# A change to a kernel

A Trainium2 kernel in raw Bass. Each change is traced through the code before it is run; then its result is given, and at the end why.

## The inputs

From the reference program:

~~~python
kernel_name = 'mk_prb_d1_jaxref_r4_10bb3b'
~~~

The reference program's inputs, by name, type and shape:

~~~text
L0_attn_x: float32 [1, 4096, 256]
L0_attn_W_in: float32 [256, 768]
L0_attn_b_in: float32 [768]
L0_attn_k0: float32 [1, 256, 128]
L0_attn_k1: float32 [1, 256, 128]
L0_attn_gamma: float32 [256]
L0_attn_beta: float32 [256]
L0_attn_W_out: float32 [256, 256]
L0_attn_b_out: float32 [256]
L0_ffn_w_gate: int32 [768, 256]
L0_ffn_w_up: int32 [768, 256]
L0_ffn_w_down: int32 [256, 768]
~~~

## The kernel

This version passes the check below. Parts that the changes do not touch are left out, as marked.

~~~python
from contextlib import ExitStack
import concourse.bass as bass
from concourse import mybir
P = 128
ALU = mybir.AluOpType
ACT = mybir.ActivationFunctionType
F32 = mybir.dt.float32
F16 = mybir.dt.float16
BF16 = mybir.dt.bfloat16
I32 = mybir.dt.int32
U32 = mybir.dt.uint32
AX = mybir.AxisListType
def hyena_ffn_kernel(nc, x, W_in, b_in, k0, k1, gamma, beta, W_out, b_out, w_gate, w_up, w_down, out):
    T, D = x.shape[1], x.shape[2]
    K = k0.shape[2]
    H = w_gate.shape[0]
    NB = T // P
    KD = D // P
    HB = H // P
    CG = 16
    CH = CG // 2
# ... lines 22 to 28 stand in the diff
    CHUNK = 512
    TPC = CHUNK // P
    NCHUNK = T // CHUNK
    STEPS = NCHUNK * HB
    SG = STEPS // NG
    PAIRS = 3 * HB // 2
    W = 2 * K
    PER_V = D * 2 * W
# ... lines 37 to 41 left out
    KTOP = 2.0 ** 8
# ... lines 43 to 47 left out
    taps_seq = nc.dram_tensor("taps_seq", [2 * PER_V + K], F16, kind="Internal").ap()
    with ExitStack() as ctx:
        def sb(name, shape, dt=F32):
            return ctx.enter_context(nc.sbuf_tensor(name, shape, dt))
        def sem(name):
            return ctx.enter_context(nc.semaphore(name))
        def bank(name):
            return ctx.enter_context(nc.psum_tensor(name, [P, 512], F32))
        res = sb("res", [P, NB, D])
        xT = sb("xT", [P, 4, T], F16)
        x1y2 = sb("x1y2", [P, D, NB])
# ... lines 59 to 61 left out
        wq = sb("wq", [P, 2, KD, 3 * D], F16)
# ... lines 63 to 69 left out
        bias = sb("bias", [P, 3 * D])
        bout = sb("bout", [P, D])
        ident32 = sb("ident32", [P, P])
        stats = sb("stats", [P, 8, 6])
        mv = sb("mv", [P, NB, 2])
        lns = sb("lns", [P, 8, NB])
        minus_half = sb("minus_half", [P, 8])
        gb = sb("gb", [P, 2, KD])
        gnorm = sb("gnorm", [P, 4, KD])
        ones = sb("ones", [P, P])
        pmw = sb("pmw", [P, P])
        dgm = sb("dgm", [P, P])
        kmax = sb("kmax", [P, 2, KD, 2])
# ... lines 83 to 87 left out
        r1, r2, r1p, nmr, ls0, r2r = (lns[:, i, :] for i in range(6))
        y1f = ybuf[:, 0:2 * D].rearrange("p (c b) -> p c b", b=NB)
        y1hl = ybuf[:, 2 * D:4 * D].bitcast(F16).rearrange("p (e c b) -> p e c b", e=2, b=NB)
        xn = ybuf[:, :].rearrange("p (r d) -> p r d", d=D)
# ... lines 92 to 101 left out
        win = borrow("b0", band_flat[0], KD * 3 * D).rearrange("p (k n) -> p k n", k=KD)
        wgm = borrow("b0", band_flat[0], KD * 3 * D).rearrange("p (k n) -> p k n", k=KD)
        tsq = borrow("b0", band_flat[0], 3 * D)
        gu_int = borrow("b1", band_flat[1], 2 * HB * D).bitcast(I32).rearrange("p (u d) -> p u d", d=D)
        kin = borrow("b1", band_flat[1], KD * 2 * K).rearrange("p (h v t) -> p h v t", h=KD, v=2)
        wsq = borrow("x0", vx_flat[0], KD * 3 * D // 2).bitcast(BF16).rearrange("p (k n) -> p k n", k=KD)
        bbc = borrow("x0", vx_flat[0], KD * P).rearrange("p (k n) -> p k n", k=KD)
        kpd = sgh[:, :, :].rearrange("p a t -> p (a t)").bitcast(F16).rearrange("p (h v e w) -> p h v e w", h=KD, v=2, e=2)
        wd_int = borrow("x1", vx_flat[1], KD * H).bitcast(I32).rearrange("p (a h) -> p a h", a=KD)
        unit_f = borrow("x1", vx_flat[1], 2 * D).rearrange("p (r d) -> p r d", r=2)
        bin_row = borrow("h0", vhl_flat[0], 3 * D)
        scl = borrow("h1", vhl_flat[1], 3 * D)
# ... lines 114 to 121 left out
        bank_c = [bank(f"bank_c{i}") for i in range(2)]
# ... lines 123 to 128 left out
        x_loaded = [sem(f"x_loaded{i}") for i in range(NBATCH)]
        win_loaded, gb_loaded, bin_loaded, bout_loaded = sem("win_loaded"), sem("gb_loaded"), sem("bin_loaded"), sem("bout_loaded")
        k_loaded, wout_loaded, int_loaded = sem("k_loaded"), sem("wout_loaded"), sem("int_loaded")
        consts_ready = sem("consts_ready")
        dve_chain, pool_chain = sem("dve_chain"), sem("pool_chain")
# ... lines 134 to 146 stand in the diff
        proj_mm, proj_ev, vx_ready, vh_ready, vl_ready = (
            sem("proj_mm"), sem("proj_ev"), sem("vx_ready"), sem("vh_ready"), sem("vl_ready"))
        res_ready, bout_added = sem("res_ready"), sem("bout_added")
        band_loaded = [[sem(f"band_loaded{v}{h}") for h in range(2)] for v in range(2)]
        conv_mm = [sem(f"conv_mm{i}") for i in range(2)]
        lo_copied, c_added, y1_ready, y1h_ready, y1l_ready, y2_ready, ymax_ready = (
            sem("lo_copied"), sem("c_added"), sem("y1_ready"), sem("y1h_ready"), sem("y1l_ready"), sem("y2_ready"), sem("ymax_ready"))
        gate_mm, up_mm, sg_ready, h_ready, hh_ready, hl_ready, down_mm, folded = (
            sem("gate_mm"), sem("up_mm"), sem("sg_ready"), sem("h_ready"), sem("hh_ready"), sem("hl_ready"),
            sem("down_mm"), sem("folded"))
        wo_max, wo_tp, wo_rm, wo_all, wo_ready = sem("wo_max"), sem("wo_tp"), sem("wo_rm"), sem("wo_all"), sem("wo_ready")
        st_ready, ysc_ready, y_tp, yh_ready, yl_ready, out_mm, out_ready = (
            sem("st_ready"), sem("ysc_ready"), sem("y_tp"), sem("yh_ready"), sem("yl_ready"), sem("out_mm"), sem("out_ready"))
        out_stored = sem("out_stored")
# ... lines 161 to 165 left out
        def col(ap, i):
            return ap[:, i:i + 1]
# ... lines 168 to 172 left out
        def pair_dst(q, e):
            if q < HB:
                return wgu[:, e, :, 2 * q * P:2 * (q + 1) * P]
            j = q - HB
            return wd[:, e, 2 * j:2 * j + 2, :]
        def batch_of(b):
            return max(m for m in range(NBATCH) if CUTS[m] <= b)
        def banks_of(G):
            return None if G >= NG - 2 else NPB * (G // 2 + 1) + 2 * (G % 2)
# ... lines 182 to 197 stand in the diff
            for h in range(KD):
                for v in range(2):
                    dst = bass.AP(taps_seq.tensor, taps_seq.offset + v * PER_V + h * P * 2 * W, [[2 * W, P], [1, 2 * W]])
                    sp.dma_start(dst, kpd[:, h, v, :, :].rearrange("p e w -> p (e w)")).then_inc(kpad_stored, 16)
            tail = bass.AP(taps_seq.tensor, taps_seq.offset + 2 * PER_V, [[K, 1], [1, K]])
            sp.dma_start(tail, kpd[0:1, 0, 0, 0, 0:K]).then_inc(kpad_stored, 16)
            sp.wait_ge(kpad_stored, 16 * 5)
            for G in range(NG):
# ... lines 206 to 212 stand in the diff
                            sp.wait_ge(conv_mm[v], 2 * (G - 1) + h + 1)
                        src = bass.AP(taps_seq.tensor, taps_seq.offset + v * PER_V + (G * CG + h * CH) * 2 * W, [[1, P], [1, CH * 2 * W]])
                        sp.dma_start(bands[:, v, h * CH:(h + 1) * CH, :, :].rearrange("p c e w -> p (c e w)"), src).then_inc(band_loaded[v][h], 16)
            SB = 4
            for i in range(NB // SB):
                sp.wait_ge(out_ready, SB * i + SB)
                sp.dma_start(out_v[:, SB * i:SB * (i + 1), :], res[:, SB * i:SB * (i + 1), :]).then_inc(out_stored, 16)
            sp.wait_ge(out_stored, 16 * (NB // SB))
        @block.tensor
        def _(pe):
# ... lines 223 to 225 left out
            pe.wait_ge(wsq_ready, 2)
            for i in range(2):
                for k in range(KD):
# ... lines 229 to 248 stand in the diff
                    for k in range(KD):
                        last = mm(o, xr[:, b % 4, 2 * e + k, :], wq[:, f, k, D:2 * D], n == 0, n == 5)
                        n += 1
                last.then_inc(x1_mm, 1)
            def project(n, b):
                r = n // NPB
# ... lines 255 to 262 left out
            def transpose_pair(q):
                pe.wait_ge(unit_ready, q + 1)
                if q > 0:
                    pe.wait_ge(unit_l, q)
                for k in range(2):
                    for r in range(2):
                        last = nc.tensor.transpose(w_bank[:, (2 * k + r) * P:(2 * k + r + 1) * P], unit_f[:, r, k * P:(k + 1) * P], ident32[:, :])
                last.then_inc(unit_tp, 1)
            def beta_weights():
                pe.wait_ge(bbc_ready, 1)
                for i in range(2):
                    for k in range(KD):
                        last = mm(bank_p[i][:, 0:half], bbc[:, k, :], win[:, k, i * half:(i + 1) * half], k == 0, k == KD - 1)
                last.then_inc(beta_mm, 1)
            def scale_columns():
                pe.wait_ge(scl_ready, 1)
                for i in range(6):
                    last = mm(w_bank[:, i:i + 1], scl[:, i * P:(i + 1) * P], ident32[:, 0:1], True, True)
                last.then_inc(sdg_mm, 1)
# ... lines 282 to 302 stand in the diff
                    if p % PB == 0 and p // PB >= 2:
                        pe.wait_ge(proj_ev, p // PB - 1)
# ... lines 305 to 312 stand in the diff
                terms = [(0, 0), (1, 0)] + ([(0, 1)] if general else [])
                if i < 8:
                    o, u, free, done = ((bank_g, h, sg_ready, gate_mm), (bank_u, HB + h, h_ready, up_mm))[i // 4]
# ... lines 316 to 326 left out
            def down_part(n, i, general):
                h = n % HB
                if i == 0:
                    pe.wait_ge(hh_ready, n + 1)
                    pe.wait_ge(hl_ready, n + 1)
                    if h == 0 and n > 0:
                        pe.wait_ge(folded, 2 * (n // HB))
# ... lines 334 to 362 left out
            def conv_channel(G, v, i):
                r, g = divmod(G, 2)
                if i % CH == 0:
                    pe.wait_ge(band_loaded[v][i // CH], 16 * (G + 1))
                if v == 0 and i == 0:
                    if g == 0:
# ... lines 369 to 375 stand in the diff
                half_unit = 4 * G + 2 * v + i // CH
                if i % CH == 0 and half_unit >= 2:
                    pe.wait_ge(c_added, half_unit - 1)
                src = vhl[:, r % 2, :, g * CG + i, :] if v == 0 else y1hl[:, :, i, :]
                o = bank_c[i // CH][:, (i % CH) * 2 * NB:(i % CH + 1) * 2 * NB].rearrange("p (e b) -> p e b", e=2)
# ... lines 381 to 388 left out
            def find_wo_max():
                pe.wait_ge(proj_ev, NPB * NR - 1)
                pe.wait_ge(wo_max, 1)
                nc.tensor.transpose(bank_p[0][:, 0:P], pmw[:, :], ident32[:, :]).then_inc(wo_tp, 1)
            def spread_wo_max():
# ... lines 394 to 403 stand in the diff
                    if G == 0:
                        ffn_step(0, general)
# ... lines 406 to 408 left out
                    if G == NG - 2:
                        spread_wo_max()
                    project_beside(banks_of(G), SG * G + 1, general)
                    if G < NG - 1:
                        convolve_beside(G, 1, SG * G + 2, general)
                    else:
                        convolve(G, 1)
                        ffn_step(SG * G + 2, general)
# ... lines 417 to 425 stand in the diff
                body(True)
            with pe.Else():
# ... lines 428 to 450 left out
            pe.wait_ge(y2_ready, 2 * NG)
            for b in range(NB + 2):
                if b < NB:
                    transpose_y(b)
                if b >= 2:
                    project_out(b - 2)
# ... lines 457 to 463 stand in the diff
            ):
                act.dma_start(dst, src).then_inc(s, 16)
            act.wait_ge(consts_ready, 1)
            nc.scalar.activation(cst[:, 20:21], minus_half[:, 0:1], ACT.Silu)
            act.wait_ge(gnorm_ready, 1)
            act.wait_ge(win_loaded, 16)
            for k in range(KD):
                nc.scalar.activation(wsq[:, k, :], win[:, k, :], ACT.Square, scale=gnorm[:, 0, k:k + 1]).then_inc(wsq_ready, 1)
            def normalise(b):
                if b in CUTS:
# ... lines 474 to 480 stand in the diff
                               x_bank[b % 3][:, 0:D].rearrange("p (k t) -> p k t", k=KD)).then_inc(xh_ready, 1)
            def reverse_x(b):
                act.wait_ge(xl_ready, b + 1)
# ... lines 484 to 489 stand in the diff
                nc.scalar.copy(vhl[:, r % 2, 0, :, PB * m:PB * (m + 1)], vx[:, r % 2, 0, :, PB * m:PB * (m + 1)]).then_inc(vh_ready, 1)
            def round_pair(q):
                act.wait_ge(unit_tp, q + 1)
# ... lines 493 to 513 stand in the diff
                    act.wait_ge(hl_ready, n - 1)
                nc.scalar.activation(sgh[:, n % 2, :], bank_g[:, :], ACT.Silu, scale=c(C_GS)).then_inc(sg_ready, 1)
# ... lines 516 to 526 left out
            def round_y1(G):
# ... lines 528 to 530 left out
                nc.scalar.activation(y1hl[:, 0, :, :], y1f[:, :, :], ACT.Copy, scale=Y1_SCALE).then_inc(y1h_ready, 1)
            act.wait_ge(ffn_consts, 1)
# ... lines 533 to 553 left out
            def scale_y(b):
                if b >= 4:
                    act.wait_ge(y_tp, b - 3)
                nc.scalar.activation(ysc[:, b % 4, :], x1y2[:, :, b:b + 1].rearrange("p c o -> p (c o)"), ACT.Copy,
                                     scale=col(st[:, 0, :], b)).then_inc(ysc_ready, 1)
# ... lines 559 to 571 left out
        def _(dve):
            chain = [0]
            def link(ins):
                chain[0] += 1
                ins.then_inc(dve_chain, 1)
                dve.wait_ge(dve_chain, chain[0])
            def power_of_two(dst, src, scale):
                link(nc.vector.tensor_scalar(dst, src, TINY, None, ALU.max))
# ... lines 580 to 609 stand in the diff
                blocks = slice(PB * m, PB * (m + 1))
                r2b = bass.AP(r2.tensor, r2.offset + PB * m, [r2.ap[0], [0, 2 * CR], [1, PB]])
                nc.vector.tensor_tensor(vx[:, r % 2, :, :, blocks].rearrange("p i c b -> p (i c) b"),
                                        bank_p[n % 2][:, :].rearrange("p (b c) -> p c b", b=PB), r2b, ALU.mult).then_inc(proj_ev, 1)
            def split_pair(q):
                dve.wait_ge(unit_h, q + 1)
                nc.vector.tensor_tensor(pair_dst(q, 1), w_bank[:, :].rearrange("p (k t) -> p k t", k=2), pair_dst(q, 0),
                                        ALU.subtract).then_inc(unit_l, 1)
            def column_scales():
                dve.wait_ge(norm_mm, 1)
                for i in range(2):
                    cols = slice(i * half, (i + 1) * half)
                    last = nc.vector.scalar_tensor_tensor(out=tsq[:, cols], in0=bank_c[i][:, 0:half], scalar=4.0 * D,
                                                          in1=tsq[:, cols], op0=ALU.mult, op1=ALU.add)
                link(last)
# ... lines 625 to 637 stand in the diff
                    cols = slice(i * half, (i + 1) * half)
                    last = nc.vector.tensor_tensor(bin_row[:, cols], bank_p[i][:, 0:half], bin_row[:, cols], ALU.add)
                last.then_inc(bin_ready, 1)
            def ffn_constants():
# ... lines 642 to 650 left out
                link(power_of_two(c(C_HS), c(C_T), TOP))
                link(nc.vector.reciprocal(c(C_FS), c(C_HS)))
                link(nc.vector.tensor_tensor(c(C_FS), c(C_FS), c(C_REC + 1), ALU.mult))
                link(nc.vector.tensor_tensor(c(C_FS), c(C_FS), c(C_REC + 2), ALU.mult))
# ... lines 655 to 661 stand in the diff
            link(nc.vector.tensor_tensor(gnorm[:, 3, :], gnorm[:, 0, :], gnorm[:, 1, :], ALU.max))
            nc.vector.scalar_tensor_tensor(out=gnorm[:, 0, :], in0=gnorm[:, 2, :], scalar=0.5, in1=gnorm[:, 3, :],
                                           op0=ALU.mult, op1=ALU.add).then_inc(gnorm_ready, 1)
            dve.wait_ge(consts_ready, 1)
# ... lines 666 to 708 stand in the diff
                nc.vector.scalar_tensor_tensor(out=sgh[:, n % 2, :], in0=bank_u[:, :], scalar=c(C_HS), in1=sgh[:, n % 2, :],
                                               op0=ALU.mult, op1=ALU.mult).then_inc(h_ready, 1)
            def split_h(n):
                dve.wait_ge(hh_ready, n + 1)
                nc.vector.tensor_tensor(hhl[:, n % 3, 1, :], sgh[:, n % 2, :], hhl[:, n % 3, 0, :], ALU.subtract).then_inc(hl_ready, 1)
            def fold(chunk):
                dve.wait_ge(down_mm, HB * (chunk + 1))
                dve.wait_ge(bout_added, TPC * (chunk + 1))
                for a in range(2):
                    tiles = res[:, TPC * chunk + 2 * a:TPC * chunk + 2 * a + 2, :].rearrange("p b d -> p (b d)")
                    nc.vector.scalar_tensor_tensor(out=tiles, in0=bank_d[a][:, :], scalar=c(C_FS), in1=tiles,
                                                   op0=ALU.mult, op1=ALU.add).then_inc(folded, 1)
            def add_halves(G, v, h):
# ... lines 722 to 725 left out
                nc.vector.tensor_tensor(y1f[:, h * CH:(h + 1) * CH, :], o[:, 0, :, :], conv_lo[:, h, :, :], ALU.add).then_inc(c_added, 1)
# ... lines 727 to 734 left out
            def output_weights():
# ... lines 736 to 745 left out
                nc.vector.tensor_reduce(pmw[:, 0:1], wout[:, :, :].rearrange("p k n -> p (k n)"), AX.X, ALU.max,
                                        apply_absolute_value=True).then_inc(wo_max, 1)
# ... lines 748 to 816 left out
        def _(pool):
            chain = [0]
            def link(ins):
                chain[0] += 1
                ins.then_inc(pool_chain, 1)
                pool.wait_ge(pool_chain, chain[0])
# ... lines 823 to 831 left out
                                         pattern=[[1, P]], channel_multiplier=1))
            nc.gpsimd.memset(kpd[:, :, :, :, :].rearrange("p h v e w -> p (h v e w)").bitcast(F32), 0.0).then_inc(consts_ready, 1)
# ... lines 834 to 849 stand in the diff
                tile = vx[:, r % 2, :, :, PB * m:PB * (m + 1)]
                row = bias[:, :]
                off = bass.AP(row.tensor, row.offset + r * CR, [row.ap[0], [2 * D, 2], [1, CR], [0, PB]])
                nc.gpsimd.tensor_tensor(tile, tile, off, ALU.add).then_inc(vx_ready, 1)
            def split_v(n):
                r, m = divmod(n, NPB)
                blocks = slice(PB * m, PB * (m + 1))
                pool.wait_ge(vh_ready, n + 1)
                nc.gpsimd.tensor_tensor(vhl[:, r % 2, 1, :, blocks], vx[:, r % 2, 0, :, blocks], vhl[:, r % 2, 0, :, blocks],
                                        ALU.subtract).then_inc(vl_ready, 1)
            def pair(q):
                src, s = pair_src(q)
# ... lines 862 to 910 stand in the diff
                r, g = divmod(G, 2)
                pool.wait_ge(c_added, 4 * G + 2 + h + 1)
                nc.gpsimd.tensor_tensor(x1y2[:, G * CG + h * CH:G * CG + (h + 1) * CH, :], y1f[:, h * CH:(h + 1) * CH, :],
                                        vx[:, r % 2, 1, g * CG + h * CH:g * CG + (h + 1) * CH, :], ALU.mult).then_inc(y2_ready, 1)
            for G in range(NG):
# ... lines 916 to 920 left out
                if banks_of(G) is not None:
                    add_bias(banks_of(G))
                    split_v(banks_of(G))
                    add_bias(banks_of(G) + 1)
# ... lines 925 to 930 stand in the diff
    import numpy as np
    import concourse.bacc as bacc
# ... lines 933 to 943 left out
~~~

## The check

Each version is built for the chip and then run in the instruction-level simulator with its race detector on. The run must end, and the outputs must be finite and agree with the reference within bounds. A version can fail by a data race, a semaphore race, a deadlock, NaN or inf, wrong values, a read of memory that it has not written, or a refusal by the build. The simulator fills memory that was never written with NaN and refuses most reads of bytes that still belong to an earlier tile.

## Change 1, to the kernel above

~~~diff
--- before.py
+++ after.py
@@ -22,7 +22,11 @@
     NG = D // CG
     CR = 32
     NR = D // CR
-    CUTS = (0, 4, 12, 20, 28, NB)
+    CUTS = (0, 4, 8, 16, 24, NB)
+    LAG = 8
+    NA = 20
+    JA = 6
+    PAIR0 = 20
     NBATCH = len(CUTS) - 1
     PB = 8
     NPB = NB // PB
@@ -134,13 +138,14 @@
         gnorm_ready, wsq_ready, norm_mm = sem("gnorm_ready"), sem("wsq_ready"), sem("norm_mm")
         bbc_ready, beta_mm, bin_ready = sem("bbc_ready"), sem("beta_mm"), sem("bin_ready")
         scl_ready, wgs_ready, wqh_ready, wql_ready, bias_ready = (
-            sem("scl_ready"), sem("wgs_ready"), sem("wqh_ready"), sem("wql_ready"), sem("bias_ready"))
+            sem("scl_ready"), [sem(f"wgs_ready{k}") for k in range(2)], sem("wqh_ready"), [sem(f"wql_ready{k}") for k in range(2)],
+            sem("bias_ready"))
         kscale_ready, kpad_ready, kpad_stored = sem("kscale_ready"), sem("kpad_ready"), sem("kpad_stored")
         sdg_mm, sdg_ready = sem("sdg_mm"), sem("sdg_ready")
         stats_ready, r_ready, r2_ready, r2r_ready = sem("stats_ready"), sem("r_ready"), sem("r2_ready"), sem("r2r_ready")
-        xn_ready, x_tp, xh_ready, xl_ready, xr_ready = (
-            sem("xn_ready"), sem("x_tp"), sem("xh_ready"), sem("xl_ready"), sem("xr_ready"))
-        x1_mm, x1_ready = sem("x1_mm"), sem("x1_ready")
+        xna_ready, xnp_ready, x_tp, xh_ready, xl_ready, xr_ready = (
+            sem("xna_ready"), sem("xnp_ready"), sem("x_tp"), sem("xh_ready"), sem("xl_ready"), sem("xr_ready"))
+        x1_mm, x1a_ready, x1v_ready, x1_biased = sem("x1_mm"), sem("x1a_ready"), sem("x1v_ready"), sem("x1_biased")
         pm_ready, pm_tp, rm_ready, max_mm = sem("pm_ready"), sem("pm_tp"), sem("rm_ready"), sem("max_mm")
         ffn_consts = sem("ffn_consts")
         unit_ready, unit_tp, unit_h, unit_l = sem("unit_ready"), sem("unit_tp"), sem("unit_h"), sem("unit_l")
@@ -182,16 +187,21 @@
         block = ctx.enter_context(nc.Block())
         @block.sync
         def _(sp):
-            for m in range(NBATCH):
+            def load_x(m):
                 s = slice(CUTS[m], CUTS[m + 1])
                 sp.dma_start(res[:, s, :], x_v[:, s, :]).then_inc(x_loaded[m], 16)
-                if m == 1:
-                    for h in range(KD):
-                        sp.dma_start(kin[:, h, 0, :], k0[0, h * P:(h + 1) * P, :]).then_inc(k_loaded, 16)
-                        sp.dma_start(kin[:, h, 1, :], k1[0, h * P:(h + 1) * P, :]).then_inc(k_loaded, 16)
+            load_x(0)
+            sp.dma_start(win[:, :, :], W_in.rearrange("(k p) n -> p k n", p=P)).then_inc(win_loaded, 16)
+            load_x(1)
+            load_x(2)
+            for h in range(KD):
+                sp.dma_start(kin[:, h, 0, :], k0[0, h * P:(h + 1) * P, :]).then_inc(k_loaded, 16)
+                sp.dma_start(kin[:, h, 1, :], k1[0, h * P:(h + 1) * P, :]).then_inc(k_loaded, 16)
             sp.dma_start(gu_int[:, 0:HB, :], w_gate.rearrange("(u p) d -> p u d", p=P)).then_inc(int_loaded, 16)
+            load_x(3)
             sp.dma_start(gu_int[:, HB:2 * HB, :], w_up.rearrange("(u p) d -> p u d", p=P)).then_inc(int_loaded, 16)
             sp.dma_start(wd_int[:, :, :], w_down.rearrange("(a p) h -> p a h", p=P)).then_inc(int_loaded, 16)
+            load_x(4)
             sp.dma_start(bout[:, :], bass.AP(b_out.tensor, b_out.offset, [[0, P], [1, D]])).then_inc(bout_loaded, 16)
             sp.dma_start(wout[:, :, :], W_out.rearrange("(k p) n -> p k n", p=P)).then_inc(wout_loaded, 16)
             sp.wait_ge(kpad_ready, 2)
@@ -206,7 +216,8 @@
                 for v in range(2):
                     for h in range(2):
                         if G == 0 and v == 0:
-                            sp.wait_ge(wql_ready, 2)
+                            for k in range(KD):
+                                sp.wait_ge(wql_ready[k], 1)
                         elif G == 0:
                             sp.wait_ge(unit_ready, HB)
                         else:
@@ -229,20 +240,28 @@
                     last = mm(bank_c[i][:, 0:half], ones16, wsq[:, k, i * half:(i + 1) * half], k == 0, k == KD - 1)
             last.then_inc(norm_mm, 1)
             def transpose_x(b):
-                pe.wait_ge(xn_ready, b + 1)
+                if b < NA:
+                    pe.wait_ge(xna_ready, b + 1)
+                else:
+                    pe.wait_ge(xnp_ready, b - NA + 1)
                 if b >= 3:
                     pe.wait_ge(xl_ready, b - 2)
-                if b in CUTS:
-                    s = slice(b, CUTS[batch_of(b) + 1])
-                    pe.wait_ge(r2_ready, batch_of(b) + 1)
+                if b - 2 in CUTS:
+                    s = slice(b - 2, CUTS[batch_of(b - 2) + 1])
+                    pe.wait_ge(r2_ready, batch_of(b - 2) + 1)
                     mm(x_bank[b % 3][:, D:D + s.stop - s.start], flip, r2[:, s], True, True)
                 for k in range(KD):
                     last = nc.tensor.transpose(x_bank[b % 3][:, k * P:(k + 1) * P], xn[:, b % 4, k * P:(k + 1) * P], ident32[:, :])
                 last.then_inc(x_tp, 1)
+            def x1_evicted(j):
+                if j < JA:
+                    pe.wait_ge(x1a_ready, j + 1)
+                else:
+                    pe.wait_ge(x1v_ready, j - JA + 1)
             def project_x1(b):
                 pe.wait_ge(xr_ready, b + 1)
                 if b >= 4 and b % 2 == 0:
-                    pe.wait_ge(x1_ready, b - 2)
+                    x1_evicted(b // 2 - 2)
                 o = bank_c[(b // 2) % 2][:, (b % 2) * D:(b % 2 + 1) * D]
                 n = 0
                 for e, f in ((0, 0), (1, 0), (0, 1)):
@@ -282,21 +301,20 @@
             def first_stage(b):
                 if b < NB:
                     transpose_x(b)
-                if b == 2:
-                    beta_weights()
-                if b == 3:
+                if b == 5:
                     scale_columns()
-                if b == 4:
+                if b == LAG:
                     pe.wait_ge(wqh_ready, 2)
-                    pe.wait_ge(wql_ready, 2)
-                if b == 11:
+                    for k in range(KD):
+                        pe.wait_ge(wql_ready[k], 1)
+                if b == 15:
                     pe.wait_ge(pm_ready, 1)
                     nc.tensor.transpose(w_bank[:, 0:P], pmw[:, :], ident32[:, :]).then_inc(pm_tp, 1)
-                if b == 13:
+                if b == 17:
                     pe.wait_ge(rm_ready, 1)
                     mm(w_bank[:, 0:4], ones[:, :], dgm[:, 0:4], True, True).then_inc(max_mm, 1)
-                p = b - 4
-                if p >= 0:
+                p = b - LAG
+                if 0 <= p < NB:
                     project_x1(p)
                     if p == 0:
                         pe.wait_ge(bin_ready, 1)
@@ -305,8 +323,8 @@
                     last = project(p // PB, p)
                     if p % PB == PB - 1:
                         last.then_inc(proj_mm, 1)
-                if b >= 16 and b % 2 == 0 and (b - 16) // 2 < PAIRS:
-                    transpose_pair((b - 16) // 2)
+                if b > PAIR0 and (b - PAIR0) % 2 == 1 and (b - PAIR0) // 2 < PAIRS:
+                    transpose_pair((b - PAIR0) // 2)
             def ffn_part(n, i, general):
                 h = n % HB
                 tok = slice(n // HB * CHUNK, (n // HB + 1) * CHUNK)
@@ -369,7 +387,8 @@
                         pe.wait_ge(vh_ready, NPB * (r + 1))
                         pe.wait_ge(vl_ready, NPB * (r + 1))
                     if G == 0:
-                        pe.wait_ge(x1_ready, NB)
+                        x1_evicted(NB // 2 - 2)
+                        x1_evicted(NB // 2 - 1)
                 if v == 1 and i == 0:
                     pe.wait_ge(y1h_ready, G + 1)
                     pe.wait_ge(y1l_ready, G + 1)
@@ -394,10 +413,6 @@
                 pe.wait_ge(wo_rm, 1)
                 mm(bank_p[0][:, 0:4], ones[:, :], dgm[:, 0:4], True, True).then_inc(wo_all, 1)
             def body(general):
-                for b in range(FORK, NB + 4):
-                    first_stage(b)
-                pe.wait_ge(unit_h, PAIRS)
-                pe.wait_ge(unit_l, PAIRS)
                 for G in range(NG):
                     if G == NG - 2:
                         find_wo_max()
@@ -417,9 +432,11 @@
                 for n in (STEPS - 2, STEPS - 1):
                     for i in range(8):
                         down_part(n, i, general)
-            FORK = 17
-            for b in range(FORK):
+            beta_weights()
+            for b in range(NB + LAG):
                 first_stage(b)
+            pe.wait_ge(unit_h, PAIRS)
+            pe.wait_ge(unit_l, PAIRS)
             pe.wait_ge(ffn_consts, 1)
             general = pe.value_load(flag[0:1, 0:1], min_val=0, max_val=1)
             with pe.If(general > 0):
@@ -457,7 +474,6 @@
         @block.scalar
         def _(act):
             for dst, src, s in (
-                (win[:, :, :], W_in.rearrange("(k p) n -> p k n", p=P), win_loaded),
                 *((gb[:, i, k:k + 1], a[k * P:(k + 1) * P].rearrange("(p o) -> p o", o=1), gb_loaded)
                   for i, a in enumerate((gamma, beta)) for k in range(KD)),
                 (bin_row[:, :], bass.AP(b_in.tensor, b_in.offset, [[0, P], [1, 3 * D]]), bin_loaded),
@@ -474,7 +490,7 @@
                     act.wait_ge(r_ready, batch_of(b) + 1)
                 if b >= 4:
                     act.wait_ge(x_tp, b - 3)
-                nc.scalar.activation(xn[:, b % 4, :], res[:, b, :], ACT.Identity, bias=col(nmr, b), scale=col(r1, b)).then_inc(xn_ready, 1)
+                nc.scalar.activation(xn[:, b % 4, :], res[:, b, :], ACT.Identity, bias=col(nmr, b), scale=col(r1, b)).then_inc(xna_ready, 1)
             def round_x(b):
                 act.wait_ge(x_tp, b + 1)
                 nc.scalar.copy(xT[:, 0:KD, b * P:(b + 1) * P],
@@ -484,6 +500,14 @@
                 if b >= 4:
                     act.wait_ge(x1_mm, b - 3)
                 nc.scalar.copy(xr[:, b % 4, :, ::-1], xT[:, :, b * P:(b + 1) * P]).then_inc(xr_ready, 1)
+            def evict_x1(j):
+                act.wait_ge(x1_mm, 2 * j + 2)
+                for b in (2 * j, 2 * j + 1):
+                    if b in CUTS:
+                        act.wait_ge(r2r_ready, batch_of(b) + 1)
+                    o = bank_c[j % 2][:, (b % 2) * D:(b % 2 + 1) * D]
+                    last = nc.scalar.activation(x1y2[:, :, b:b + 1].rearrange("p c o -> p (c o)"), o, ACT.Copy, scale=col(r2r, b))
+                last.then_inc(x1a_ready, 1)
             def round_v(n):
                 r, m = divmod(n, NPB)
                 act.wait_ge(vx_ready, n + 1)
@@ -493,21 +517,23 @@
                 nc.scalar.copy(pair_dst(q, 0), w_bank[:, :].rearrange("p (k t) -> p k t", k=2)).then_inc(unit_h, 1)
             normalise(0)
             normalise(1)
-            for b in range(NB + 6):
-                if b + 2 < NB:
+            for b in range(NB + LAG + 5):
+                if b + 2 < NA:
                     normalise(b + 2)
                 if b < NB:
                     round_x(b)
                 if b == 2:
                     for k in range(KD):
-                        act.wait_ge(wgs_ready, k + 1)
+                        act.wait_ge(wgs_ready[k], 1)
                         nc.scalar.copy(wq[:, 0, k, :], wgm[:, k, :]).then_inc(wqh_ready, 1)
-                if 0 <= b - 2 < NB:
-                    reverse_x(b - 2)
-                if b >= 17 and b % 2 == 1 and (b - 17) // 2 < PAIRS:
-                    round_pair((b - 17) // 2)
-                if b >= 13 and (b - 13) % PB == 0:
-                    round_v((b - 13) // PB)
+                if 0 <= b - LAG + 2 < NB:
+                    reverse_x(b - LAG + 2)
+                if b >= LAG + 2 and (b - LAG) % 2 == 0 and (b - LAG) // 2 - 1 < JA:
+                    evict_x1((b - LAG) // 2 - 1)
+                if b > PAIR0 and (b - PAIR0) % 2 == 1 and (b - PAIR0) // 2 < PAIRS:
+                    round_pair((b - PAIR0) // 2)
+                if b >= LAG + 10 and (b - LAG - 10) % PB == 0 and (b - LAG - 10) // PB < NPB:
+                    round_v((b - LAG - 10) // PB)
             def silu(n):
                 act.wait_ge(gate_mm, n + 1)
                 if n >= 2:
@@ -580,30 +606,32 @@
                 link(nc.vector.reciprocal(dst, dst))
                 link(nc.vector.tensor_scalar(dst.bitcast(U32), dst.bitcast(U32), EXPONENT, None, ALU.bitwise_and))
                 return nc.vector.tensor_scalar(dst, dst, scale, None, ALU.mult)
-            def layernorm_stats(m):
-                dve.wait_ge(x_loaded[m], 16)
-                for b in range(CUTS[m], CUTS[m + 1]):
-                    last = nc.vector.bn_stats(stats[:, b - CUTS[m], :], res[:, b, :])
-                link(last)
-                for b in range(CUTS[m], CUTS[m + 1]):
-                    last = nc.vector.bn_aggr(mv[:, b, :], stats[:, b - CUTS[m], :])
-                last.then_inc(stats_ready, 1)
+            def layernorm_stats(first, last):
+                for b in range(first, last):
+                    if b in CUTS:
+                        dve.wait_ge(x_loaded[batch_of(b)], 16)
+                    ins = nc.vector.bn_stats(stats[:, b % 8, :], res[:, b, :])
+                link(ins)
+                for b in range(first, last):
+                    ins = nc.vector.bn_aggr(mv[:, b, :], stats[:, b % 8, :])
+                if last in CUTS:
+                    ins.then_inc(stats_ready, 1)
             def split_x(b):
                 dve.wait_ge(xh_ready, b + 1)
-                if b in CUTS:
-                    s = slice(b, CUTS[batch_of(b) + 1])
+                if b - 2 in CUTS:
+                    s = slice(b - 2, CUTS[batch_of(b - 2) + 1])
                     nc.vector.tensor_copy(r2r[:, s], x_bank[b % 3][:, D:D + s.stop - s.start]).then_inc(r2r_ready, 1)
                 nc.vector.tensor_tensor(xT[:, KD:2 * KD, b * P:(b + 1) * P], x_bank[b % 3][:, 0:D].rearrange("p (k t) -> p k t", k=KD),
                                         xT[:, 0:KD, b * P:(b + 1) * P], ALU.subtract).then_inc(xl_ready, 1)
-            def evict_x1(b):
-                dve.wait_ge(x1_mm, b + 1 if b % 2 else b + 2)
-                if b == 0:
-                    dve.wait_ge(bias_ready, 1)
-                if b in CUTS:
-                    dve.wait_ge(r2r_ready, batch_of(b) + 1)
-                o = bank_c[(b // 2) % 2][:, (b % 2) * D:(b % 2 + 1) * D]
-                nc.vector.scalar_tensor_tensor(out=x1y2[:, :, b:b + 1].rearrange("p c o -> p (c o)"), in0=o, scalar=col(r2r, b),
-                                               in1=bias[:, D:2 * D], op0=ALU.mult, op1=ALU.add).then_inc(x1_ready, 1)
+            def evict_x1(j):
+                dve.wait_ge(x1_mm, 2 * j + 2)
+                for b in (2 * j, 2 * j + 1):
+                    if b in CUTS:
+                        dve.wait_ge(r2r_ready, batch_of(b) + 1)
+                pair = slice(2 * j, 2 * j + 2)
+                scales = bass.AP(r2r.tensor, r2r.offset + 2 * j, [r2r.ap[0], [0, D], [1, 2]])
+                nc.vector.tensor_tensor(x1y2[:, :, pair], bank_c[j % 2][:, :].rearrange("p (b c) -> p c b", b=2), scales,
+                                        ALU.mult).then_inc(x1v_ready, 1)
             def scale_bank(n):
                 r, m = divmod(n, NPB)
                 dve.wait_ge(proj_mm, n + 1)
@@ -625,13 +653,11 @@
                 link(nc.vector.tensor_scalar(scl.bitcast(I32), tsq.bitcast(I32), 1, EXPONENT, ALU.logical_shift_right, ALU.bitwise_and))
                 nc.vector.tensor_scalar(scl.bitcast(I32), scl.bitcast(I32), -1.0, float(205 << 23), ALU.mult, ALU.add).then_inc(scl_ready, 1)
                 dve.wait_ge(scl_ready, 1)
-                for k in range(KD):
-                    nc.vector.scalar_tensor_tensor(out=wgm[:, k, :], in0=win[:, k, :], scalar=gb[:, 0, k:k + 1], in1=scl,
-                                                   op0=ALU.mult, op1=ALU.mult).then_inc(wgs_ready, 1)
+                nc.vector.scalar_tensor_tensor(out=wgm[:, 0, :], in0=win[:, 0, :], scalar=gb[:, 0, 0:1], in1=scl,
+                                               op0=ALU.mult, op1=ALU.mult).then_inc(wgs_ready[0], 1)
             def split_input_weights():
-                for k in range(KD):
-                    dve.wait_ge(wqh_ready, k + 1)
-                    nc.vector.tensor_tensor(wq[:, 1, k, :], wgm[:, k, :], wq[:, 0, k, :], ALU.subtract).then_inc(wql_ready, 1)
+                dve.wait_ge(wqh_ready, 1)
+                nc.vector.tensor_tensor(wq[:, 1, 0, :], wgm[:, 0, :], wq[:, 0, 0, :], ALU.subtract).then_inc(wql_ready[0], 1)
             def input_bias():
                 dve.wait_ge(beta_mm, 1)
                 for i in range(2):
@@ -655,7 +681,7 @@
                 link(nc.vector.tensor_scalar(c(C_FS), c(C_FS), 1.0 / 127.0 / 127.0, None, ALU.mult))
                 link(nc.vector.tensor_reduce(c(C_T), c(C_MAX, 3), AX.X, ALU.max))
                 nc.vector.tensor_scalar(flag[:, :], c(C_T), EXACT, None, ALU.is_gt).then_inc(ffn_consts, 1)
-            layernorm_stats(0)
+            layernorm_stats(0, 4)
             dve.wait_ge(gb_loaded, 16 * 2 * KD)
             link(nc.vector.scalar_tensor_tensor(out=gnorm[:, 0:2, :], in0=gb[:, :, :], scalar=-1.0, in1=gb[:, :, :], op0=ALU.mult, op1=ALU.max))
             nc.vector.tensor_tensor(gnorm[:, 2, :], gnorm[:, 0, :], gnorm[:, 1, :], ALU.min)
@@ -666,43 +692,51 @@
             for k in range(KD):
                 last = nc.vector.tensor_scalar(bbc[:, k, :], ones[:, :], gb[:, 1, k:k + 1], None, ALU.mult)
             last.then_inc(bbc_ready, 1)
-            layernorm_stats(1)
             dve.wait_ge(bin_loaded, 16)
             link(nc.vector.scalar_tensor_tensor(out=tsq, in0=bin_row, scalar=2.0, in1=bin_row, op0=ALU.mult, op1=ALU.mult))
-            column_scales()
-            dve.wait_ge(k_loaded, 64)
-            link(nc.vector.tensor_reduce(kmax[:, 0, :, :], kin[:, :, :, :], AX.X, ALU.max, apply_absolute_value=True))
-            power_of_two(kmax[:, 1, :, :].rearrange("p h v -> p (h v)"), kmax[:, 0, :, :].rearrange("p h v -> p (h v)"), KTOP).then_inc(kscale_ready, 1)
-            for b in range(1, NB + 7):
-                if b in (3, 10, 13):
-                    layernorm_stats({3: 2, 10: 3, 13: 4}[b])
+            for b in range(1, NB + LAG + 5):
+                if b == 1:
+                    layernorm_stats(4, 8)
+                elif b in (2, 3, 4):
+                    layernorm_stats(3 * b + 2, min(3 * b + 5, 16))
+                elif b + 11 < NB:
+                    layernorm_stats(b + 11, b + 12)
                 if b - 1 < NB:
                     split_x(b - 1)
-                if b == 4:
+                if b == 1:
+                    column_scales()
+                if b == 2:
                     split_input_weights()
+                if b == 6:
                     input_bias()
                     dve.wait_ge(sdg_mm, 1)
                     nc.vector.tensor_copy(sdg[:, :], w_bank[:, 0:6]).then_inc(sdg_ready, 1)
-                if 0 <= b - 6 < NB and b % 2 == 1:
-                    evict_x1(b - 7)
-                    evict_x1(b - 6)
-                if b >= 12 and (b - 12) % PB == 0:
-                    scale_bank((b - 12) // PB)
-                if b == 9:
-                    dve.wait_ge(int_loaded, 48)
-                    for i, src in enumerate((gu_int[:, 0:HB, :].rearrange("p u d -> p (u d)"),
-                                             gu_int[:, HB:2 * HB, :].rearrange("p u d -> p (u d)"),
-                                             wd_int[:, :, :].rearrange("p a h -> p (a h)"))):
-                        last = nc.vector.tensor_reduce(pmw[:, i:i + 1], src, AX.X, ALU.max, apply_absolute_value=True)
-                    last.then_inc(pm_ready, 1)
-                if b == 12:
+                if b == 7:
+                    dve.wait_ge(k_loaded, 64)
+                    link(nc.vector.tensor_reduce(kmax[:, 0, :, :], kin[:, :, :, :], AX.X, ALU.max, apply_absolute_value=True))
+                    power_of_two(kmax[:, 1, :, :].rearrange("p h v -> p (h v)"), kmax[:, 0, :, :].rearrange("p h v -> p (h v)"),
+                                 KTOP).then_inc(kscale_ready, 1)
+                if b >= LAG + 2 and (b - LAG) % 2 == 0 and JA <= (b - LAG) // 2 - 1 < NB // 2:
+                    evict_x1((b - LAG) // 2 - 1)
+                if b >= LAG + 8 and (b - LAG - 8) % PB == 0 and (b - LAG - 8) // PB < NPB:
+                    scale_bank((b - LAG - 8) // PB)
+                if b in (12, 13, 14):
+                    if b == 12:
+                        dve.wait_ge(int_loaded, 48)
+                    i = b - 12
+                    src = (gu_int[:, 0:HB, :].rearrange("p u d -> p (u d)"), gu_int[:, HB:2 * HB, :].rearrange("p u d -> p (u d)"),
+                           wd_int[:, :, :].rearrange("p a h -> p (a h)"))[i]
+                    last = nc.vector.tensor_reduce(pmw[:, i:i + 1], src, AX.X, ALU.max, apply_absolute_value=True)
+                    if b == 14:
+                        last.then_inc(pm_ready, 1)
+                if b == 16:
                     dve.wait_ge(pm_tp, 1)
                     link(nc.vector.tensor_reduce(c(C_T), w_bank[:, 0:P], AX.X, ALU.max))
                     nc.vector.tensor_scalar(dgm[:, :], ident32[:, :], c(C_T), None, ALU.mult).then_inc(rm_ready, 1)
-                if b == 14:
+                if b == 18:
                     ffn_constants()
-                if b >= 18 and b % 2 == 0 and (b - 18) // 2 < PAIRS:
-                    split_pair((b - 18) // 2)
+                if b > PAIR0 + 1 and (b - PAIR0) % 2 == 0 and (b - PAIR0) // 2 - 1 < PAIRS:
+                    split_pair((b - PAIR0) // 2 - 1)
             def hidden(n):
                 dve.wait_ge(sg_ready, n + 1)
                 dve.wait_ge(up_mm, n + 1)
@@ -834,16 +868,22 @@
             def layernorm_scales(m):
                 pool.wait_ge(stats_ready, m + 1)
                 s = slice(CUTS[m], CUTS[m + 1])
-                mean, var, half_power = mv[:, s, 0], mv[:, s, 1], minus_half[:, 0:s.stop - s.start]
+                mean, var = mv[:, s, 0], mv[:, s, 1]
+                half_power = minus_half[:, 0:s.stop - s.start]
                 link(nc.gpsimd.tensor_scalar(ls0[:, s], var, EPS, None, ALU.add))
                 link(nc.gpsimd.tensor_tensor(r1[:, s], ls0[:, s], half_power, ALU.pow))
-                nc.gpsimd.tensor_scalar(r1p[:, s], r1[:, s], 1.0, None, ALU.add)
                 link(nc.gpsimd.tensor_tensor(nmr[:, s], mean, r1[:, s], ALU.mult))
                 nc.gpsimd.tensor_scalar(nmr[:, s], nmr[:, s], -1.0, None, ALU.mult).then_inc(r_ready, 1)
                 link(nc.gpsimd.tensor_tensor(ls0[:, s], var, r1[:, s], ALU.mult))
                 link(nc.gpsimd.tensor_tensor(ls0[:, s], ls0[:, s], r1[:, s], ALU.mult))
                 link(nc.gpsimd.tensor_scalar(ls0[:, s], ls0[:, s], EPS, None, ALU.add))
                 nc.gpsimd.tensor_tensor(r2[:, s], ls0[:, s], half_power, ALU.pow).then_inc(r2_ready, 1)
+                nc.gpsimd.tensor_scalar(r1p[:, s], r1[:, s], 1.0, None, ALU.add)
+            def normalise(b):
+                if b == NA or b in CUTS:
+                    pool.wait_ge(r_ready, batch_of(b) + 1)
+                pool.wait_ge(x_tp, b - 3)
+                nc.gpsimd.tensor_scalar(xn[:, b % 4, :], res[:, b, :], col(r1, b), col(nmr, b), ALU.mult, ALU.add).then_inc(xnp_ready, 1)
             def add_bias(n):
                 r, m = divmod(n, NPB)
                 pool.wait_ge(proj_ev, n + 1)
@@ -862,49 +902,79 @@
                 if q > 0:
                     pool.wait_ge(unit_tp, q)
                 nc.gpsimd.tensor_scalar(unit_f[:, :, :], src, s, None, ALU.mult).then_inc(unit_ready, 1)
-            def taps():
+            spans = ((kin[:, :, 0, ::-1], slice(P, 2 * P)), (kin[:, :, 1, :], slice(P - 1, 2 * P - 1)))
+            def scale_taps(h):
                 pool.wait_ge(kscale_ready, 1)
-                for h in range(KD):
-                    for v in range(2):
-                        last = nc.gpsimd.tensor_scalar(kin[:, h, v, :], kin[:, h, v, :], kmax[:, 1, h, v:v + 1], None, ALU.mult)
-                link(last)
-                spans = ((kin[:, :, 0, ::-1], slice(P, 2 * P)), (kin[:, :, 1, :], slice(P - 1, 2 * P - 1)))
+                for v in range(2):
+                    last = nc.gpsimd.tensor_scalar(kin[:, h, v, :], kin[:, h, v, :], kmax[:, 1, h, v:v + 1], None, ALU.mult)
+                if h == KD - 1:
+                    link(last)
+            def round_taps():
                 for v, (taps, where) in enumerate(spans):
                     last = nc.gpsimd.tensor_copy(kpd[:, :, v, 0, where], taps)
                 link(last)
-                for v, (taps, where) in enumerate(spans):
-                    nc.gpsimd.tensor_tensor(kpd[:, :, v, 1, where], taps, kpd[:, :, v, 0, where], ALU.subtract).then_inc(kpad_ready, 1)
+            def split_taps(v):
+                taps, where = spans[v]
+                nc.gpsimd.tensor_tensor(kpd[:, :, v, 1, where], taps, kpd[:, :, v, 0, where], ALU.subtract).then_inc(kpad_ready, 1)
+            def add_x1_bias(G):
+                if G == 0:
+                    pool.wait_ge(x1a_ready, JA)
+                    pool.wait_ge(x1v_ready, NB // 2 - JA)
+                tile = x1y2[:, G * CG:(G + 1) * CG, :]
+                row = bias[:, :]
+                off = bass.AP(row.tensor, row.offset + D + G * CG, [row.ap[0], [1, CG], [0, NB]])
+                nc.gpsimd.tensor_tensor(tile, tile, off, ALU.add).then_inc(x1_biased, 1)
             def residual(b):
-                pool.wait_ge(xn_ready, b + 1)
+                if b < NA:
+                    pool.wait_ge(xna_ready, b + 1)
+                else:
+                    pool.wait_ge(xnp_ready, b - NA + 1)
                 link(nc.gpsimd.tensor_scalar(res[:, b, :], res[:, b, :], col(r1p, b), col(nmr, b), ALU.mult, ALU.add))
                 nc.gpsimd.tensor_tensor(res[:, b, :], res[:, b, :], bout[:, :], ALU.add).then_inc(bout_added, 1)
             layernorm_scales(0)
-            layernorm_scales(1)
-            taps()
-            layernorm_scales(2)
-            pool.wait_ge(bin_ready, 1)
-            nc.gpsimd.tensor_tensor(bias[:, :], bin_row, scl, ALU.mult).then_inc(bias_ready, 1)
-            layernorm_scales(3)
-            add_bias(0)
-            layernorm_scales(4)
-            pool.wait_ge(ffn_consts, 1)
-            for q in range(PAIRS):
-                if q == 3 or q == 7:
-                    add_bias((q + 1) // 4)
-                pair(q)
-                if q in (1, 5):
-                    split_v(q // 4)
-            split_v(2)
+            pool.wait_ge(win_loaded, 16)
+            link(nc.gpsimd.tensor_scalar(wgm[:, 1, :], win[:, 1, :], gb[:, 0, 1:2], None, ALU.mult))
+            pool.wait_ge(scl_ready, 1)
+            nc.gpsimd.tensor_tensor(wgm[:, 1, :], wgm[:, 1, :], scl, ALU.mult).then_inc(wgs_ready[1], 1)
+            for b in range(1, NB + LAG + 5):
+                if b == 1:
+                    layernorm_scales(1)
+                if b == 2:
+                    pool.wait_ge(wqh_ready, 2)
+                    nc.gpsimd.tensor_tensor(wq[:, 1, 1, :], wgm[:, 1, :], wq[:, 0, 1, :], ALU.subtract).then_inc(wql_ready[1], 1)
+                if b == 5:
+                    layernorm_scales(2)
+                if b == 7:
+                    pool.wait_ge(bin_ready, 1)
+                    nc.gpsimd.tensor_tensor(bias[:, :], bin_row, scl, ALU.mult).then_inc(bias_ready, 1)
+                if b in (8, 9):
+                    scale_taps(b - 8)
+                if b == 10:
+                    round_taps()
+                if b in (11, 12):
+                    split_taps(b - 11)
+                if b == 13:
+                    layernorm_scales(3)
+                if b == 21:
+                    layernorm_scales(4)
+                if NA <= b + 2 < NB:
+                    normalise(b + 2)
+                if b >= LAG + 9 and (b - LAG - 9) % PB == 0 and (b - LAG - 9) // PB < NPB:
+                    add_bias((b - LAG - 9) // PB)
+                if b >= LAG + 11 and (b - LAG - 11) % PB == 0 and (b - LAG - 11) // PB < NPB:
+                    split_v((b - LAG - 11) // PB)
+                if b == PAIR0:
+                    pool.wait_ge(ffn_consts, 1)
+                if b >= PAIR0 and (b - PAIR0) % 2 == 0 and (b - PAIR0) // 2 < PAIRS:
+                    pair((b - PAIR0) // 2)
+            add_x1_bias(0)
             pool.wait_ge(bout_loaded, 16)
-            residual(0)
-            residual(1)
-            add_bias(3)
-            residual(2)
-            residual(3)
-            split_v(3)
+            for b in range(TPC):
+                residual(b)
             def gate_1(G, h):
                 chans = slice(h * CH, (h + 1) * CH)
                 pool.wait_ge(c_added, 4 * G + h + 1)
+                pool.wait_ge(x1_biased, G + 1)
                 nc.gpsimd.tensor_tensor(y1f[:, chans, :], y1f[:, chans, :], x1y2[:, G * CG + h * CH:G * CG + (h + 1) * CH, :],
                                         ALU.mult).then_inc(y1_ready, 1)
             def gate_2(G, h):
@@ -925,6 +995,8 @@
                     split_v(banks_of(G) + 1)
                 gate_2(G, 0)
                 gate_2(G, 1)
+                if G < NG - 1:
+                    add_x1_bias(G + 1)
 _INS = ["L0_attn_x", "L0_attn_W_in", "L0_attn_b_in", "L0_attn_k0", "L0_attn_k1", "L0_attn_gamma", "L0_attn_beta",
         "L0_attn_W_out", "L0_attn_b_out", "L0_ffn_w_gate", "L0_ffn_w_up", "L0_ffn_w_down"]
 def kernel(**inputs):
~~~

### Trace

1. The hunks in order.
 - CUTS becomes (0,4,8,16,24,NB); LAG=8, NA=20, JA=6 and PAIR0=20 are new.
 - Semaphores: wgs_ready and wql_ready become lists; xn_ready splits into xna/xnp; x1_ready splits into x1a/x1v; x1_biased is new.
 - SP: load_x is reordered, W_in moves here from ACT, and the first band load waits on both wql_ready entries.
 - PE: transpose_x waits on xna/xnp, the r2 flip moves to b-2 in CUTS, x1_evicted is new, the stage lag is 8, and all stages run before the If.
 - ACT: it normalises only b<20, and evict_x1 handles j<6.
 - DVE: stats are cut up (slots b%8), evict_x1 handles j≥6 without bias, and wgm/wq work covers k=0 only.
 - Pool: wgm[:,1] and wq[:,1,1], normalise for b≥20, taps in pieces, add_x1_bias, one interleaved loop.

2. Sizes. ffn steps SG*G to SG*G+2 suggest SG=3, so HB=6 and PAIRS=9. unit_f plus wd_int is then 512+1536 floats, exactly vx_flat[1] (2·32·32). Do all pairs fit the loops? PE runs b≤39, with pair 8 at b=37. ACT reaches it at 37, DVE at 38 and Pool at 36. All nine are issued.

3. Stats. Ranges are (0,4), (4,8), (8,11), (11,14), (14,16), then single blocks from b=5 (block 16) to b=20 (block 31). `if last in CUTS` fires at 4, 8, 16, 24 and 32, giving five increments. x_loaded is waited on at 0, 4, 8, 16 and 24. Within each range the b%8 slots are distinct. Each range closes `link(ins)` before its bn_aggr.

4. r2r. Flips happen at b=2, 6, 10, 18 and 26, each with batch_of(b-2). split_x uses the same test, so r2r_ready reaches 5. ACT evictions at 0, 4 and 8 wait for 1, 2 and 3. DVE j=8 (block 16) waits for 4 and j=12 for 5. DVE j=6 reads batch 2, copied by DVE at its b=11; the links of ffn_constants at b=18 lie between.

5. bank_c. project_x1(4) waits x1a≥1, project_x1(14) waits x1a≥6 (j=5), and project_x1(16) waits x1v≥1. Could the even block's first_mm damage its neighbour? It clears bits only, as the PSUM page says, and the bank was evicted beforehand; the odd block's clear leaves the even data standing. conv at G=0 waits for j=14 and j=15. No collision.

6. Deadlock, first trips. Pool's pre-loop scl_ready wait needs DVE b=1, hence split_x(0), hence ACT round_x(0), hence PE transpose 0, which needs only r_ready 1. ACT b=2 waits for both wgs entries, then normalise(4) needs r_ready 2. In fact normalise(4) comes before the wgs wait; stats_ready 2 was issued at DVE b=1 and Pool's layernorm_scales(1) follows scl_ready, so it is met. PE b=8 needs bin_ready from DVE b=6, which needs sdg_mm from PE b=5. No cycle.

7. Deadlock, middle. ACT normalise(16) at b=14 needs Pool b=13, which needs DVE b=12. PE b=15 needs pm_ready from DVE b=14; DVE b=16 needs pm_tp from PE 15; PE 17 needs rm_ready from DVE 16; DVE 18 needs max_mm if the omitted part of ffn_constants waits on it. PE 20 needs xnp 1 from Pool b=18, after add_bias(0), which needs DVE 16 and PE 15. Pool b=21 needs stats 5 from DVE 20. All edges point backwards.

8. Deadlock, end. DVE evict j=15 and scale_bank(3) fall at b=40, Pool add_bias(3) at 41, ACT round_v(3) at 42, Pool split_v(3) at 43; the loops run to 44. Counts agree.

9. Pool normalise. The xn slot is b%4; `pool.wait_ge(x_tp, b - 3)` means transpose b-4 is complete. For b=20 r_ready≥4 and for b=24 r_ready≥5; the scales were issued at Pool b=13 and 21. The write is safe.

10. add_x1_bias. Offset D+G*CG with [[1,CG],[0,NB]] matches the [P,16,32] tile. Pool wrote bias at b=7 and later links pass before add_x1_bias. G=0 waits for x1a≥6 and x1v≥10, so the removed bias wait on DVE loses nothing. gate_1 waits x1_biased≥G+1.

11. Band loads over win/wgm. Does SP overwrite win before the beta matmuls have read it? SP first waits kpad_ready 2, issued at Pool b=11 and 12, after Pool's bin_ready, after DVE's beta_mm. Ordered.

12. New operands of Pool's first weights instruction: `link(nc.gpsimd.tensor_scalar(wgm[:, 1, :], win[:, 1, :], gb[:, 0, 1:2], None, ALU.mult))`. win comes through SP and is covered by `pool.wait_ge(win_loaded, 16)`. Who writes gb, and what orders that write with this read? gb is filled by four DMAs on ACT's queue, each incrementing gb_loaded. The printed wait on it is `dve.wait_ge(gb_loaded, 16 * 2 * KD)`.

13. Does another wait carry gb to Pool? Before this read Pool waits stats_ready≥1 in layernorm_scales(0), its own pool_chain links, and win_loaded. stats_ready 1 is incremented by the last bn_aggr of layernorm_stats(0, 4), which DVE issues before its gb_loaded wait. `pool.wait_ge(scl_ready, 1)` would carry gb through DVE, but it stands after the read. win_loaded is raised by an SP DMA; the DMA page of the Trainium skill says nothing orders DMAs across engines and that only the full completion count shows data landed. Previously both wgm products ran on DVE, behind its gb_loaded wait. Pool lines 823-831 are left out, beside the constant setup; no printed Pool line waits on gb_loaded.

14. The read of gb[:,0,1] therefore runs unordered with the ACT-queue DMA that writes it. Whether stale NaN bytes are met depends on timing: gb is small and queued early while win is large, so the values may well be present. The missing order holds on every schedule, though.

15. Remaining: r1p now trails the r2 increment, and later residuals follow other links. sgh holding kpd until kpad_stored depends on ACT lines 533-553, left out and untouched.

16. Weighing. Counts, banks and loop order hold. The fault is Pool's gb read with no edge from gb_loaded. The race detector should report it as an SBUF race between the gb DMA and Pool. A read of unwritten gb is possible but depends on schedule and ranks below. The forecast is a data race.

Verdict before the run: it fails with a data race (chance of passing: 8 in 100).

### Result

The version failed with a data race.

~~~text
RaceCondition: Single-core race (core 0)
READ(gb) without proper synchronization with prior op WRITE(gb) that updates gb_loaded to 32, but this READ only waited on gb_loaded >= 0. The prior op is SDMA packets on HWDGE queue of Activation (qActDynamicHW) engines 0,1,2,3,4,5,6,7,8,9,10,11,12,13,14,15 (#1 on engine 0).
Prior Instruction I-10815 : ACT DMACopy out=[dt.float32@gb_set+1:[[4, 128], [1, 1]]] in=[dt.float32@in_L0_attn_gamma_set+128:[[1, 128], [1, 1]]] queue=qActDynamicHW mode=Copy oob_is_err=True cce_op=AluOpType.bypass single_packet=False ant_dge_precooked=True  update:S[gb_loaded]+=16
Current Instruction I-12868 :  PL TensorScalarPtr wait:S[win_loaded]>=16 out=[dt.float32@bands_set+2304:[[8192, 128], [1, 768]]] in=[dt.float32@bands_set+768:[[8192, 128], [1, 768]], dt.float32@gb_set+1:[[4, 128], [1, 1]]] op0=AluOpType.mult reverse0=False op1=AluOpType.bypass reverse1=False apply_transpose=False is_tensor_scalar_addr=False is_scalar_tensor_tensor=False is_tensor_tensor_scan=False negate_second_output=False  update:S[pool_chain]++1
~~~

## Trying a fix

Steps 12 to 14 found this. I-10815 writes `gb_set+1`, gamma's second half, and takes `gb_loaded` to 32; I-12868 is Pool's first `wgm[:, 1, :]` product, seen with `gb_loaded >= 0`. Pool must wait for all four loads, count 64, before that read.

~~~diff
--- before.py
+++ after.py
@@ -933,4 +933,5 @@
                 nc.gpsimd.tensor_tensor(res[:, b, :], res[:, b, :], bout[:, :], ALU.add).then_inc(bout_added, 1)
             layernorm_scales(0)
+            pool.wait_ge(gb_loaded, 16 * 2 * KD)
             pool.wait_ge(win_loaded, 16)
             link(nc.gpsimd.tensor_scalar(wgm[:, 1, :], win[:, 1, :], gb[:, 0, 1:2], None, ALU.mult))
~~~

All four `gb` loads share `gb_loaded`, so only 64 proves that gamma's second half has landed. ACT issues them before its first wait, so the new Pool wait cannot close a cycle. DVE's `gb` reads keep their own wait, and ACT's `gnorm` path follows it. The risk left is a second fault in the large reordering, hidden because the run stopped early; the printed counts, slots and bank reuse show none. Chance of passing: 82 in 100.

The patched version passed the check.

The run confirms the added order and shows no second fault behind it; the patched version was not run on a chip. The patch cures the fault: Pool's scale read now follows the full count of the four `gb` loads. It keeps the k = 1 product on Pool and every other part of the change, and gives up only Pool's freedom to start that product before those loads land. No other printed place needs the wait.

## Why change 1 failed

The deciding rule is the DMA page's in the Trainium skill: nothing orders DMAs across engines, and the full completion count is the order an author has. In the passing kernel both products ran on DVE in a loop over k, behind `dve.wait_ge(gb_loaded, 16 * 2 * KD)`.

On a chip Pool could read the scale before it lands and produce wrong weights for that half; not run there.

The trace in hindsight. The forecast was right. Steps 12 and 13 decided it, by asking who writes gb and which earlier wait could carry that write to Pool.

Step 6 has two false links. One is "PE b=8 needs bin_ready from DVE b=6, which needs sdg_mm from PE b=5". `bin_ready` is raised inside `input_bias()`, which waits on `beta_mm`; DVE's `sdg_mm` wait comes after it. The other is that PE transpose 0 "needs only r_ready 1": on PE it also stands behind `pe.wait_ge(wsq_ready, 2)` and the `bbc_ready` wait in `beta_weights()`, both met by work before the loops of ACT and DVE. The absence of a cycle still holds.

The patched version differs from the failing one only by the added wait, so the step 7 doubt about `ffn_constants` and the step 15 doubt about sgh, both resting on left-out lines, produced no failure in the simulator. Step 13 also leaned on unprinted Pool lines 823-831; the message's `>= 0` settles that no wait on gb_loaded stood there.

To carry over. When one iteration of a loop moves to another engine, list every operand it reads, the small per-partition scalars included, and find on the new engine, before the read, a wait that carries each operand's load; a wait that follows the read does not count, and neither does one on a DMA of another queue, unless that DMA was itself issued only after the operand's load had landed.
